# A change to a kernel

A Trainium2 kernel in raw Bass. Each change is traced through the code before it is run; then its result is given, and at the end why.

## The inputs

From the reference program:

~~~python
kernel_name = 'mk_gnn_resnorm_d2_gnn_r8_b3f411'
~~~

The reference program's inputs, by name, type and shape:

~~~text
x: float32 [6250, 128]
src: int32 [106250]
dst: int32 [106250]
edge_type_8: int32 [106250]
L0_gnn_W1: float32 [256, 128]
L0_gnn_b1: float32 [128]
L0_gnn_W2: float32 [128, 128]
L0_gnn_b2: float32 [128]
L0_gnn_gamma: float32 [128]
L0_gnn_beta: float32 [128]
L1_gnn_W1: float32 [8, 128, 128]
L1_gnn_root1: float32 [128, 128]
L1_gnn_b1: float32 [128]
L1_gnn_W2: float32 [8, 128, 128]
L1_gnn_root2: float32 [128, 128]
L1_gnn_b2: float32 [128]
L1_gnn_W3: float32 [8, 128, 128]
L1_gnn_root3: float32 [128, 128]
L1_gnn_b3: float32 [128]
L1_gnn_res_w: float32 [128, 128]
L1_gnn_res_b: float32 [128]
~~~

## The kernel

This version passes the check below. Parts that the changes do not touch are left out, as marked.

~~~python
from contextlib import ExitStack, nullcontext
import concourse.bass as bass
from concourse import mybir
ALU = mybir.AluOpType
ACT = mybir.ActivationFunctionType
AX = mybir.AxisListType
F32 = mybir.dt.float32
BF16 = mybir.dt.bfloat16
I32 = mybir.dt.int32
SP, DVE = mybir.EngineType.SP, mybir.EngineType.DVE
P = 128
WINDOW = 16
GROUP = 4
SLOTS = 4
CHUNK = 4 * P
BIG = 2.0 ** 100
SPLIT = 3
EPS = 1e-5
EXP_LIMIT = 30.0
def run_steps(engine, step, count, lag, unroll):
    first = 2 * unroll
    assert lag <= first
    stop = count - count % unroll
    for s in range(first):
        step(s, s % unroll)
    with engine.Fori(first // unroll, stop // unroll) as i:
        for phase in range(unroll):
            step(i * unroll + phase, phase)
    for s in range(stop, count + lag):
        step(s, s % unroll)
def active(s, lag, count):
    return not isinstance(s, int) or 0 <= s - lag < count
def later(s, n):
    return not isinstance(s, int) or s >= n
def build_gnn(nc, x, src, dst, edge_type, w1, b1, w2, b2, gamma, beta, conv_w, conv_root, conv_b, res_w, res_b, out):
    N, D = x.shape
    E = src.shape[0]
    R = conv_w[0].shape[0]
    LAYERS = len(conv_w)
    assert D == P and R * WINDOW == P
    UNIT = P * GROUP * SLOTS
    GROUPS = -(-E // UNIT) * SLOTS
    TILES = GROUPS * GROUP
    BLOCKS = -(-(TILES + GROUP * SLOTS) // P)
    COLS = BLOCKS * P
    CHUNKS = -(-N // CHUNK)
    NP = -(-N // P) * P
    LAST = NP - (CHUNKS - 1) * CHUNK
    assert NP >= N + WINDOW and LAST % P == 0 and CHUNKS % 2 == 1
# ... lines 50 to 56 stand in the diff
        sems = []
        def sb(name, shape, dt=F32):
            return ctx.enter_context(nc.sbuf_tensor(name, shape, dt))
        def sem(name):
            s = ctx.enter_context(nc.semaphore(name))
            sems.append(s)
            return s
        def dram(name, shape, dt=F32):
            return nc.dram_tensor(name, shape, dt).ap()
        p_tab = dram("p_tab", [NP * SPLIT, P], BF16)
        q_tab = dram("q_tab", [NP, P])
        h_tab = dram("h_tab", [NP, P])
        x1_tab = dram("x1_tab", [NP, P])
        rel_tab = dram("rel_tab", [COLS, P], BF16)
        reset_tab = dram("reset_tab", [COLS, P], BF16)
        fac_tab = dram("fac_tab", [NP, SPLIT * R], BF16)
        acc = sb("acc", [P, NP])
        res_buf = sb("res_buf", [P, max(NP, TILES * R)])
        type_hot = res_buf[:, 0:TILES * R].rearrange("p (t r) -> p t r", r=R)
        cnt = sb("cnt", [R, NP])
        ident = sb("ident", [P, P])
# ... lines 78 to 80 left out
        big_mat = sb("big_mat", [P, P])
# ... lines 82 to 87 left out
        w2m = sb("w2m", [P, P])
        cols = sb("cols", [P, 4 + LAYERS + 1])
        w_all = sb("w_all", [P, (LAYERS + 1) * R * P])
        root_all = sb("root_all", [P, (LAYERS + 1) * P])
        w_cur = sb("w_cur", [P, R * P])
# ... lines 93 to 101 left out
        keys = sb("keys", [P, COLS, 2])
# ... lines 103 to 109 left out
        rows = sb("rows", [P, SLOTS * GROUP, P])
        idx_stage = sb("idx_stage", [P, SLOTS * GROUP], I32)
        arena = sb("arena", [P, 9 * 1024])
        def carve():
            at = [0]
            def take(shape, dt=F32, parts=P):
# ... lines 116 to 119 left out
                v = arena[0:parts, at[0]:at[0] + words]
                at[0] += words
                assert at[0] <= 9 * 1024
                if dt != F32:
                    v = v.bitcast(dt)
                names = "abcd"[:len(shape)]
                if len(shape) > 1:
                    v = v.rearrange("p (" + " ".join(names) + ") -> p " + " ".join(names),
                                    **{names[k]: shape[k] for k in range(1, len(shape))})
                return v
            return take
        banks = [ctx.enter_context(nc.psum_tensor(f"bank{i}", [P, 512], F32)) for i in range(8)]
        chain = sem("chain")
        act_chain = sem("act_chain")
        landed = sem("landed")
        landed2 = [sem(f"landed2_{k}") for k in range(2)]
        landed3 = [sem(f"landed3_{k}") for k in range(2)]
        stored = [sem(f"stored_{k}") for k in range(2)]
# ... lines 138 to 143 stand in the diff
            "hot_ready", "z_done", "clamp_ready", "recip_ready", "g_ready"))
        m_done, scan_done, turned, turned_copied, select_ready, window_done, merged = (sem(n) for n in (
            "m_done", "scan_done", "turned", "turned_copied", "select_ready", "window_done", "merged"))
        stood = sem("stood")
        spread_ready, spread_done, z_copied, scaled = (sem(n) for n in (
            "spread_ready", "spread_done", "z_copied", "scaled"))
        def block_end():
            numbers = [s.num for s in sems]
            span = range(min(numbers), max(numbers) + 1)
            assert len(span) == len(sems)
            nc.gpsimd.dma_reset(span)
            nc.gpsimd.sem_clear(span)
            nc.all_engine_barrier()
        def stand(engine):
            engine.sem_inc(stood, 1)
        def linker(engine, semaphore):
            count = [0]
            def link(instruction):
                count[0] += 1
                instruction.then_inc(semaphore, 1)
                engine.wait_ge(semaphore, count[0])
# ... lines 165 to 174 left out
        with nc.Block() as block:
            @block.sync
            def _(sp):
# ... lines 178 to 187 left out
                sp.dma_start(w2m[:, :], w2).then_inc(landed2[0], 16)
                sp.dma_start(b1_rows[:, :], b1.rearrange("(a n) -> a n", a=1).to_broadcast([P, P])).then_inc(landed3[0], 16)
                with nc.allow_non_contiguous_dma("one value per partition"):
                    for k, vec in enumerate([b2, gamma, beta, res_b] + list(conv_b)):
                        sp.dma_start(cols[:, k:k + 1], vec.rearrange("(n a) -> n a", a=1)).then_inc(landed3[0], 16)
                for k in range(LAYERS):
                    sp.dma_start(w_all[:, k * R * P:(k + 1) * R * P].rearrange("p (r n) -> p r n", n=P),
# ... lines 195 to 198 left out
                sp.wait_ge(scan_done, 1)
# ... lines 200 to 223 left out
            def _(dve):
# ... lines 225 to 237 left out
                nc.vector.tensor_copy(lasts[:, :, 0:P - 1], starts[:, :, 1:P]).then_inc(scan_done, 1)
# ... lines 239 to 247 left out
                nc.vector.tensor_scalar(iota_split[:, :], iota_p[:, :], 0.0, None, ALU.mult).then_inc(hot_ready, 1)
                dve.wait_ge(z_done, 1)
# ... lines 250 to 279 left out
            def _(pe):
                pe.wait_ge(hot_ready, 1)
                for k in range(2):
                    last = nc.tensor.transpose(banks[0][0:1, k * P:(k + 1) * P], pair[:, k:k + 1], ident[:, :])
# ... lines 284 to 286 left out
                for n, table in enumerate((src_f, type_f, lasts)):
                    for a in range(BLOCKS):
                        last = nc.tensor.transpose(banks[1 + 2 * n + a // GROUP][:, (a % GROUP) * P:(a % GROUP + 1) * P],
# ... lines 290 to 298 left out
        def window_tables(sweeps=None, by_edge=False):
            def guard(engine):
                return engine.If(sweeps > 1) if sweeps is not None else nullcontext()
            with nc.Block() as block:
# ... lines 303 to 352 left out
                def _(pe):
                    with guard(pe):
                        pe.wait_ge(hot_ready, 1)
                        for a in range(BLOCKS):
                            nc.tensor.transpose(banks[a // GROUP][:, (a % GROUP) * P:(a % GROUP + 1) * P], rel[:, a, :],
                                                ident[:, :])
                            last = nc.tensor.transpose(banks[2 + a // GROUP][0:1, (a % GROUP) * P:(a % GROUP + 1) * P],
# ... lines 360 to 369 left out
        with nc.Block() as block:
# ... lines 371 to 397 left out
            def _(pe):
                def step(c, k):
                    if active(c, 0, CHUNKS):
                        n = width(c) // P
                        pe.wait_ge(landed2[k], (c // 2 + 1) * 16 if isinstance(c, int) else (c - k) * 8 + 16)
                        if later(c, 2):
                            pe.wait_ge(turned_copied, c - 1)
                        for t in range(n):
                            last = nc.tensor.transpose(banks[k][:, t * P:(t + 1) * P], x_ring[:, k, t, :], ident[:, :])
                        last.then_inc(turned, 1)
                    if active(c, 1, CHUNKS):
                        d, j = c - 1, (k + 1) % 2
                        n = width(d) // P
                        pe.wait_ge(turned_copied, d + 1)
# ... lines 412 to 414 left out
                        for t in range(n):
                            nc.tensor.matmul(banks[2 + j][:, t * P:(t + 1) * P], xt[:, j, t * P:(t + 1) * P],
                                             w_pq[:, 0:P], start=(t == 0), stop=True, skip_group_check=True)
                            last = nc.tensor.matmul(banks[4 + j][:, t * P:(t + 1) * P], xt[:, j, t * P:(t + 1) * P],
                                                    w_pq[:, P:2 * P], start=(t == 0), stop=True, skip_group_check=True)
                        last.then_inc(z_done, 1)
                run_steps(pe, step, CHUNKS, 1, 2)
            @block.scalar
            def _(act):
                def step(c, k):
                    if active(c, 0, CHUNKS):
                        w = width(c)
                        act.wait_ge(turned, c + 1)
                        if later(c, 2):
                            act.wait_ge(z_done, c - 1)
                        nc.scalar.copy(xt[:, k, 0:w], banks[k][:, 0:w]).then_inc(turned_copied, 1)
                    if active(c, 1, CHUNKS):
                        d, j = c - 1, (k + 1) % 2
                        n = width(d) // P
                        act.wait_ge(z_done, d + 1)
                        if later(d, 2):
                            act.wait_ge(stored2[j], (d // 2) * 16 if isinstance(d, int) else (d - j) * 8)
                        nc.scalar.copy(q_rows[:, j, 0:n, :], banks[4 + j][:, 0:n * P].rearrange("p (t d) -> p t d", d=P)).then_inc(z_copied, 1)
                run_steps(act, step, CHUNKS, 1, 2)
            @block.gpsimd
            def _(pool):
                pool.wait_ge(turned, CHUNKS - 2)
                pool.memset(x_ring[:, (CHUNKS - 1) % 2, 0, :], 0.0).then_inc(filled, 1)
            @block.vector
            def _(dve):
                dve.memset(acc[:, :], -BIG)
                dve.memset(cnt[:, :], 0.0)
                def step(c, k):
                    n = width(c) // P
                    left, parts = p_f[:, k, 0:n, :], p_parts[:, k, 0:n, :, :]
                    dve.wait_ge(z_done, c + 1)
                    if later(c, 2):
                        dve.wait_ge(stored[k], (c // 2) * 16 if isinstance(c, int) else (c - k) * 8)
                    link_at = c * 5
                    nc.vector.tensor_tensor(left, banks[2 + k][:, 0:n * P].rearrange("p (t d) -> p t d", d=P),
                                            b1_rows[:, None, :].to_broadcast([P, n, P]), ALU.add).then_inc(chain, 1)
# ... lines 456 to 464 left out
                    nc.vector.tensor_copy(parts[:, :, 2, :], left).then_inc(m_done, 1)
                run_steps(dve, step, CHUNKS, 0, 2)
        block_end()
        take = carve()
        rel_ring = take([SLOTS, GROUP * P], BF16, WINDOW * SPLIT)
        reset_ring = take([SLOTS, GROUP * P], BF16)
        p_ring = take([SLOTS * GROUP, P], BF16, WINDOW * SPLIT)
        hot = take([2, GROUP * P], BF16, WINDOW * SPLIT)
        zc = take([2, GROUP * P])
        er = take([2, GROUP * P])
        g_t = take([2, GROUP * P])
        scanned = take([2, GROUP * P])
        scanned_t = take([2, GROUP, P])
        select = take([2, GROUP, 2, WINDOW])
        rel_flat = rel_tab.rearrange("t e -> (t e)")
        reset_flat = reset_tab.rearrange("t e -> (t e)")
        def gather_rows(pool, table, reader_done):
            def body(i):
                for g in range(SLOTS):
                    pool.wait_ge(idx_ready, i * SLOTS + g + 1)
                    if not isinstance(i, int):
                        pool.wait_ge(reader_done, (i - 1) * SLOTS + g + 1)
                    stand(pool)
                    for t in range(g * GROUP, (g + 1) * GROUP):
                        pool.indirect_dma_start(rows[:, t, :], None, table,
                                                bass.IndirectOffsetOnAxis(ap=idx_stage[:, t:t + 1], axis=0)
                                                ).then_inc(row_landed[t], 16)
            body(0)
            with pool.Fori(1, GROUPS // SLOTS) as i:
                body(i)
        def stage_indices(act, s, k):
            stand(act)
            nc.scalar.copy(idx_stage[:, k * GROUP:(k + 1) * GROUP],
                           src_c[:, bass.ds(s * GROUP, GROUP)]).then_inc(idx_ready, 1)
        def rows_here(pe, s, k, t):
            pe.wait_ge(row_landed[k * GROUP + t], (s // SLOTS + 1) * 16 if isinstance(s, int) else (s - k) * 4 + 16)
        def tile_bases(engine, s):
            _, values = nc.values_load_multi_w_load_instructions(
                base_i[0:1, bass.ds(s * GROUP, GROUP)], engines=[engine], min_val=0, max_val=N,
                skip_runtime_bounds_check_because="the tables hold no base above N")
            return values
        def edge_sweep():
            with nc.Block() as block:
                @block.gpsimd
                def _(pool):
                    gather_rows(pool, q_tab, z_done)
# ... lines 511 to 657 stand in the diff
                                skip_runtime_bounds_check_because="the kernel works it out from spans of at most N")
        with nc.Fori(0, sweeps):
            edge_sweep()
            window_tables(sweeps, True)
        take = carve()
        nodes_ok = take([STAT])
        stats = take([N // STAT, 6])
        mv = take([8])
        factor = take([NP // P, R])
        factor_parts = take([NP // P, SPLIT, R], BF16)
        with nc.Block() as block:
            @block.sync
            def _(sp):
                sp.wait_ge(spread_ready, 1)
                with nc.allow_non_contiguous_dma("rows of 48 bytes"):
                    sp.dma_start(fac_tab.rearrange("(t p) m -> p t m", p=P),
# ... lines 674 to 676 left out
            def _(pe):
                for t in range(NP // P):
                    last = nc.tensor.transpose(banks[0][:, t * R:(t + 1) * R], cnt[:, t * P:(t + 1) * P], ident[0:R, 0:R])
                last.then_inc(turned, 1)
            @block.vector
            def _(dve):
                link = linker(dve, chain)
                dve.wait_ge(turned, 1)
                link(nc.vector.tensor_scalar(factor, banks[0][:, 0:NP // P * R].rearrange("p (t r) -> p t r", r=R),
                                             facts[:, 3:4], 1.0, ALU.mult, ALU.max))
# ... lines 687 to 693 left out
                def part(s, k):
                    here = acc[:, bass.ds(s * STAT, STAT)]
                    at = 2 * s
                    if later(s, 1):
                        dve.wait_ge(scaled, at + s)
                    nc.vector.tensor_scalar(nodes_ok, here, -BIG / 2, None, ALU.is_gt).then_inc(scaled, 1)
                    dve.wait_ge(scaled, at + s + 1)
                    nc.vector.scalar_tensor_tensor(out=here, in0=here, scalar=cols[:, 0:1], in1=nodes_ok, op0=ALU.add,
                                                   op1=ALU.mult).then_inc(scaled, 1)
                    dve.wait_ge(scaled, at + s + 2)
                    nc.vector.bn_stats(stats[:, bass.ds(s, 1), :], here).then_inc(scaled, 1)
# ... lines 705 to 709 left out
                nc.vector.tensor_scalar(mv[:, 2:3], mv[:, 1:2], EPS, None, ALU.add).then_inc(hot_ready, 1)
# ... lines 711 to 716 left out
            def _(act):
                act.wait_ge(hot_ready, 1)
# ... lines 719 to 733 left out
        def ln_stats_of(dve, k, n, at):
            for t in range(n):
                last = nc.vector.bn_stats(ln_stats[:, k, t, :], v_rows[:, k, t, :])
            last.then_inc(chain, 1)
            dve.wait_ge(chain, at + 1)
            stand(dve)
            for t in range(n):
                last = nc.vector.bn_aggr(ln_mv[:, k, t, :], ln_stats[:, k, t, :])
            last.then_inc(chain, 1)
            dve.wait_ge(chain, at + 2)
            nc.vector.tensor_scalar(ln_sd[:, k, 0:n], ln_mv[:, k, 0:n, 1], EPS, None, ALU.add).then_inc(hot_ready, 1)
        def ln_apply(dve, k, n, at):
            nc.vector.reciprocal(ln_sd[:, k, 0:n], ln_sd[:, k, 0:n]).then_inc(chain, 1)
            dve.wait_ge(chain, at)
            for t in range(n):
                last = nc.vector.tensor_scalar(x1_rows[:, k, t, :], v_rows[:, k, t, :], ln_mv[:, k, t, 0:1],
                                               ln_sd[:, k, t:t + 1], ALU.subtract, ALU.mult)
            last.then_inc(scaled, 1)
        def ln_root(act, k, n):
            nc.scalar.activation(ln_sd[:, k, 0:n], ln_sd[:, k, 0:n], ACT.Sqrt).then_inc(recip_ready, 1)
        def half16(c, k):
            return (c // 2) * 16 if isinstance(c, int) else (c - k) * 8
        with nc.Block() as block:
            @block.sync
            def _(sp):
                def step(c, k):
                    if active(c, 0, CHUNKS):
# ... lines 761 to 765 left out
                        else:
                            sp.dma_start(x_rows[:, k, :, :],
                                         x[bass.ds(c * CHUNK, CHUNK), :].rearrange("(t p) d -> p t d", p=P)).then_inc(landed2[k], 16)
                    if active(c, 2, CHUNKS):
# ... lines 770 to 772 left out
                        for table, done in ((h_tab, stored), (x1_tab, stored2)):
                            sp.dma_start(table[bass.ds(d * CHUNK, n * P), :].rearrange("(t p) d -> p t d", p=P),
                                         x1_rows[:, k, 0:n, :]).then_inc(done[k], 16)
# ... lines 776 to 780 left out
            def _(act):
                def step(c, k):
                    if active(c, 0, CHUNKS):
                        w = width(c)
                        if later(c, 2):
                            act.wait_ge(turned, c - 1)
                        nc.scalar.activation(y_t[:, k, 0:w], acc[:, bass.ds(c * CHUNK, w)], ACT.Identity,
                                             bias=norm[:, 1:2], scale=norm[:, 0:1]).then_inc(clamp_ready, 1)
                        act.wait_ge(hot_ready, c + 1)
                        ln_root(act, k, w // P)
                    if active(c, 1, CHUNKS):
                        d, j = c - 1, (k + 1) % 2
                        w = width(d)
                        act.wait_ge(m_done, d + 1)
                        if later(d, 2):
                            act.wait_ge(window_done, d - 1)
                        nc.scalar.copy(x1_t[:, j, 0:w], banks[2 + j][:, 0:w]).then_inc(turned_copied, 1)
                        act.wait_ge(window_done, d + 1)
                        stand(act)
                        nc.scalar.copy(acc[:, bass.ds(d * CHUNK, w)], banks[4 + j][:, 0:w]).then_inc(z_copied, 1)
# ... lines 801 to 804 left out
            def _(pe):
                def step(c, k):
                    if active(c, 0, CHUNKS):
                        n = width(c) // P
                        pe.wait_ge(clamp_ready, c + 1)
                        if later(c, 2):
                            pe.wait_ge(filled, c - 1)
                        for t in range(n):
                            last = nc.tensor.transpose(banks[k][:, t * P:(t + 1) * P], y_t[:, k, t * P:(t + 1) * P], ident[:, :])
                        last.then_inc(turned, 1)
                    if active(c, 1, CHUNKS):
# ... lines 816 to 818 left out
                        if later(d, 2):
                            pe.wait_ge(turned_copied, d - 1)
                        for t in range(w // P):
                            last = nc.tensor.transpose(banks[2 + j][:, t * P:(t + 1) * P], x1_rows[:, j, t, :], ident[:, :])
                        last.then_inc(m_done, 1)
                        pe.wait_ge(turned_copied, d + 1)
# ... lines 825 to 827 left out
                        nc.tensor.matmul(banks[6 + j][:, 0:w], resw_sb[:, :], x1_t[:, j, 0:w], start=True, stop=True
                                         ).then_inc(window_done, 1)
                run_steps(pe, step, CHUNKS, 1, 2)
            @block.vector
            def _(dve):
                def step(c, k):
                    n = width(c) // P
                    dve.wait_ge(turned, c + 1)
# ... lines 836 to 838 left out
                    nc.vector.tensor_tensor(v_rows[:, k, 0:n, :], banks[k][:, 0:n * P].rearrange("p (t d) -> p t d", d=P),
                                            x_rows[:, k, 0:n, :], ALU.add).then_inc(filled, 1)
                    dve.wait_ge(filled, c + 1)
                    ln_stats_of(dve, k, n, c * 3)
                    dve.wait_ge(recip_ready, c + 1)
                    if later(c, 2):
                        dve.wait_ge(stored[k], half16(c, k))
                        dve.wait_ge(stored2[k], half16(c, k))
                        dve.wait_ge(m_done, c - 1)
                    ln_apply(dve, k, n, c * 3 + 3)
                run_steps(dve, step, CHUNKS, 0, 2)
            @block.gpsimd
            def _(pool):
                pool.wait_ge(filled, CHUNKS - 2)
                pool.memset(x_rows[:, (CHUNKS - 1) % 2, 0, :], 0.0).then_inc(spread_ready, 1)
        block_end()
        take = carve()
        rel_ring16 = take([SLOTS, GROUP * P], BF16, WINDOW)
        fac_ring = take([SLOTS * GROUP, SPLIT * R], BF16, WINDOW)
        hot16 = take([2, GROUP * P], BF16, WINDOW)
        type_sel = take([2, GROUP, 1, R])
        fac_sel = take([2, GROUP, SPLIT * R])
# ... lines 861 to 867 stand in the diff
                def _(pool):
                    gather_rows(pool, h_tab, z_done)
                @block.sync
                def _(sp):
                    def step(s, k):
                        if later(s, SLOTS):
                            sp.wait_ge(m_done, s - SLOTS + 1)
                        sp.dma_start(rel_ring16[:, k, :], rel_flat[None, bass.ds(s * (GROUP * P), GROUP * P)]
                                     .to_broadcast([WINDOW, GROUP * P])).then_inc(side_landed[k], 16)
                        for t, b in enumerate(tile_bases(SP, s)):
                            sp.dma_start(fac_ring[:, k * GROUP + t, :], fac_tab[bass.ds(b, WINDOW), :]
# ... lines 879 to 886 stand in the diff
                        b = k % 2
                        if active(s, 0, GROUPS):
                            side_here(pe, s, k)
                            pe.wait_ge(hot_ready, s + 1)
                            if later(s, 2):
                                pe.wait_ge(scaled, s - 1)
                            for t in range(GROUP):
                                last = nc.tensor.matmul(banks[6 + b][:, t * SPLIT * R:(t + 1) * SPLIT * R],
                                                        hot16[:, b, t * P:(t + 1) * P], fac_ring[:, k * GROUP + t, :],
                                                        start=(t == 0), stop=True, skip_group_check=True)
                            last.then_inc(m_done, 1)
                        if active(s, 2, GROUPS):
                            j = s - 2
                            pe.wait_ge(select_ready, j + 1)
                            if later(j, 2):
                                pe.wait_ge(z_copied, j - 1)
                            for t in range(GROUP):
                                rows_here(pe, j, (k + 2) % SLOTS, t)
                                last = nc.tensor.matmul(banks[b][:, t * P:(t + 1) * P], rows[:, (k + 2) % SLOTS * GROUP + t, :],
                                                        onehot[:, b, t, :], start=(t == 0), stop=True, skip_group_check=True)
                            last.then_inc(z_done, 1)
                        if k % 2 and active(s, 4, GROUPS):
                            j, q = s - 4, k // 2
                            pe.wait_ge(z_copied, j + 1)
                            if later(j, 4):
                                pe.wait_ge(merged, (j - 3) * GROUP)
                            for r in range(R):
                                last = nc.tensor.matmul(banks[4 + q][:, 0:2 * GROUP * WINDOW].rearrange("p (t n) -> p t n", n=WINDOW),
                                                        w_cur[:, r * P:(r + 1) * P],
                                                        z_sb[:, q, :, r, :], start=(r == 0), stop=(r == R - 1))
                            last.then_inc(window_done, 2)
                    run_steps(pe, step, GROUPS, 4, SLOTS)
                @block.scalar
                def _(act):
                    for k in range(SLOTS):
                        stage_indices(act, k, k)
                    def step(s, k):
                        if active(s, 3, GROUPS):
                            j, q, half = s - 3, ((k + 1) % SLOTS) // 2, (k + 1) % 2
                            act.wait_ge(z_done, j + 1)
                            if later(j, 4):
                                act.wait_ge(window_done, j - 3 if half else j - 2)
                            nc.scalar.copy(z_sb[:, q, half * GROUP:(half + 1) * GROUP, :, :],
                                           banks[(k + 1) % 2][:, :].rearrange("p (t r n) -> p t r n", r=R, n=WINDOW)
                                           ).then_inc(z_copied, 1)
                            stage_indices(act, j + SLOTS, (k + 1) % SLOTS)
                    run_steps(act, step, GROUPS, 3, SLOTS)
                @block.vector
                def _(dve):
                    def step(s, k):
                        b, c = k % 2, (k + 1) % 2
                        if active(s, 0, GROUPS):
                            side_here(dve, s, k)
                            if later(s, 2):
                                dve.wait_ge(m_done, s - 1)
                            nc.vector.tensor_scalar(hot16[:, b, :], rel_ring16[:, k, :], iota_p[0:WINDOW, :], None,
                                                    ALU.is_equal).then_inc(hot_ready, 1)
                        if active(s, 6, GROUPS):
                            j, q = s - 6, 1 - k // 2
                            dve.wait_ge(window_done, j + 2 if k % 2 == 0 else j + 1)
                            for t, w in enumerate(tile_bases(DVE, j)):
                                if later(j, 1) or t:
                                    dve.wait_ge(merged, j * GROUP + t)
                                col = (b * GROUP + t) * WINDOW
                                nc.vector.tensor_tensor(acc[:, bass.ds(w, WINDOW)], acc[:, bass.ds(w, WINDOW)],
                                                        banks[4 + q][:, col:col + WINDOW], ALU.add).then_inc(merged, 1)
                        if active(s, 1, GROUPS):
                            j = s - 1
                            if later(j, 2):
                                dve.wait_ge(z_done, j - 1)
# ... lines 957 to 960 left out
                            dve.wait_ge(m_done, j + 1)
                            nc.vector.tensor_tensor(fac_sel[:, c, :, :].rearrange("p t (c r) -> p t c r", r=R),
                                                    banks[6 + c][:, 0:GROUP * SPLIT * R].rearrange("p (t c r) -> p t c r", c=SPLIT, r=R),
                                                    type_sel[:, c, :, :, :].to_broadcast([P, GROUP, SPLIT, R]),
                                                    ALU.mult).then_inc(scaled, 1)
                            dve.wait_ge(scaled, j + 1)
                            nc.vector.tensor_reduce(edge_fac[:, c, :], fac_sel[:, c, :, :], AX.X, ALU.add).then_inc(chain, 1)
                            dve.wait_ge(chain, j * 2 + 2)
                            for t in range(GROUP):
                                last = nc.vector.tensor_scalar(onehot[:, c, t, :], iota_row[:, :],
                                                               key_rn[:, bass.ds(j * GROUP + t, 1)], edge_fac[:, c, t:t + 1],
                                                               ALU.is_equal, ALU.mult)
                            last.then_inc(select_ready, 1)
# ... lines 974 to 979 left out
        def node_update(layer):
            with nc.Block() as block:
                @block.scalar
                def _(act):
                    nc.scalar.copy(root_cur[:, :], root_all[:, bass.ds((layer + 1) * P, P)]).then_inc(act_chain, 1)
                    def step(c, k):
                        if active(c, 0, CHUNKS):
                            w = width(c)
                            if later(c, 2):
                                act.wait_ge(g_ready, c - 1)
                            nc.scalar.activation(relu_t[:, k, 0:w], acc[:, bass.ds(c * CHUNK, w)], ACT.Relu,
                                                 bias=b_cur[:, :]).then_inc(clamp_ready, 1)
# ... lines 992 to 1022 left out
                def _(pe):
                    pe.wait_ge(act_chain, 1)
                    def step(c, k):
# ... lines 1026 to 1029 left out
                        for t in range(w // P):
                            last = nc.tensor.transpose(banks[k][:, t * P:(t + 1) * P], h_t[:, k, t * P:(t + 1) * P], ident[:, :])
# ... lines 1032 to 1124 left out
~~~

## The check

Each version is built for the chip and then run in the instruction-level simulator with its race detector on. The run must end, and the outputs must be finite and agree with the reference within bounds. A version can fail by a data race, a semaphore race, a deadlock, NaN or inf, wrong values, a read of memory that it has not written, or a refusal by the build. The simulator fills memory that was never written with NaN and refuses most reads of bytes that still belong to an earlier tile. The race detector takes semaphore waits and drains, with what follows from them, as order. Queue order serves between TensorE's matmuls and transposes, except in the row-tile case below; on another engine it does not order a compute instruction's write after an earlier compute instruction's read, whatever the distance. It also counts as data races, when nothing orders them, two engines on one PSUM bank and 32-partition quadrant, reads included; two matmuls from different row tiles of one tiling mode into one bank and quadrant; and two Pool instructions in which different Q7 cores both read or both write the same 16 partitions, the cores being counted from each operand's start partition. A wait on an engine's compute instruction covers its earlier compute instructions. Most reads of SBUF or PSUM bytes last written under another tensor's name are refused, padding included.

## Change 1, to the kernel above

~~~diff
--- before.py
+++ after.py
@@ -50,7 +50,8 @@
     PAD_DST = 2 * N
     MAX_STEPS = (N - 1) // WINDOW
     STAT = next(n for n in range(512, 0, -1) if N % n == 0)
-    SIDE = 16 * (2 + GROUP)
+    SIDE = 16 * (1 + GROUP)
+    HALF = 2 * GROUP * WINDOW
     def width(c):
         return (LAST if c == CHUNKS - 1 else CHUNK) if isinstance(c, int) else CHUNK
     with ExitStack() as ctx:
@@ -138,6 +139,7 @@
         stored2 = [sem(f"stored2_{k}") for k in range(2)]
         filled = sem("filled")
         row_landed = [sem(f"row_landed{t}") for t in range(SLOTS * GROUP)]
+        reset_landed = [sem(f"reset_landed{g}") for g in range(SLOTS // 2)]
         side_landed = [sem(f"side_landed{g}") for g in range(SLOTS)]
         idx_ready, gather_go = sem("idx_ready"), sem("gather_go")
         hot_ready, z_done, clamp_ready, recip_ready, g_ready = (sem(n) for n in (
@@ -511,147 +513,165 @@
                 @block.sync
                 def _(sp):
                     def step(s, k):
-                        if later(s, SLOTS):
-                            sp.wait_ge(scan_done, s - SLOTS + 1)
-                        sp.dma_start(rel_ring[:, k, :], rel_flat[None, bass.ds(s * (GROUP * P), GROUP * P)]
-                                     .to_broadcast([WINDOW * SPLIT, GROUP * P])).then_inc(side_landed[k], 16)
-                        sp.dma_start(reset_ring[:, k, :], reset_flat[None, bass.ds(s * (GROUP * P), GROUP * P)]
-                                     .to_broadcast([P, GROUP * P])).then_inc(side_landed[k], 16)
-                        for t, b in enumerate(tile_bases(SP, s)):
-                            sp.dma_start(p_ring[:, k * GROUP + t, :], p_tab[bass.ds(b * SPLIT, WINDOW * SPLIT), :]
-                                         ).then_inc(side_landed[k], 16)
-                    run_steps(sp, step, GROUPS, 0, SLOTS)
+                        if active(s, 0, GROUPS):
+                            if later(s, SLOTS):
+                                sp.wait_ge(z_done, s - SLOTS + 1)
+                            sp.dma_start(rel_ring[:, k, :], rel_flat[None, bass.ds(s * (GROUP * P), GROUP * P)]
+                                         .to_broadcast([WINDOW * SPLIT, GROUP * P])).then_inc(side_landed[k], 16)
+                            for t, b in enumerate(tile_bases(SP, s)):
+                                sp.dma_start(p_ring[:, k * GROUP + t, :], p_tab[bass.ds(b * SPLIT, WINDOW * SPLIT), :]
+                                             ).then_inc(side_landed[k], 16)
+                        if k % 2 == 0 and active(s, 2, GROUPS):
+                            j, q = s - 2, 1 - k // 2
+                            if later(j, SLOTS):
+                                sp.wait_ge(scan_done, j - 2)
+                            sp.dma_start(reset_ring[:, 2 * q:2 * q + 2, :], reset_flat[None, bass.ds(j * (GROUP * P), 2 * GROUP * P)]
+                                         .rearrange("a (g e) -> a g e", g=2).to_broadcast([P, 2, GROUP * P])
+                                         ).then_inc(reset_landed[q], 16)
+                    run_steps(sp, step, GROUPS, 2, SLOTS)
                 def side_here(engine, s, k):
                     engine.wait_ge(side_landed[k], (s // SLOTS + 1) * SIDE if isinstance(s, int) else (s - k) * (SIDE // SLOTS) + SIDE)
                 @block.tensor
                 def _(pe):
                     def step(s, k):
-                        b = k % 2
-                        if active(s, 0, GROUPS):
-                            side_here(pe, s, k)
-                            pe.wait_ge(hot_ready, s + 1)
-                            if later(s, 2):
-                                pe.wait_ge(g_ready, s - 1)
+                        b, c = k % 2, (k + 1) % 2
+                        if active(s, 5, GROUPS):
+                            j = s - 5
+                            pe.wait_ge(scan_done, j + 1)
+                            if later(j, 1):
+                                pe.wait_ge(turned_copied, j)
                             for t in range(GROUP):
-                                rows_here(pe, s, k, t)
-                                nc.tensor.matmul(banks[b][:, t * P:(t + 1) * P], rows[:, k * GROUP + t, :], ident[:, :],
-                                                 start=(t == 0), stop=False, skip_group_check=True)
-                                last = nc.tensor.matmul(banks[b][:, t * P:(t + 1) * P], p_ring[:, k * GROUP + t, :],
-                                                        hot[:, b, t * P:(t + 1) * P], start=False, stop=True,
-                                                        skip_group_check=True)
-                            last.then_inc(z_done, 1)
-                        if active(s, 2, GROUPS):
-                            pe.wait_ge(g_ready, s - 1)
-                            if later(s, 4):
-                                pe.wait_ge(scan_done, s - 3)
-                            nc.tensor.matmul(banks[2 + b][:, :], w2m[:, :], g_t[:, b, :], start=True, stop=True).then_inc(m_done, 1)
-                        if active(s, 4, GROUPS):
-                            pe.wait_ge(scan_done, s - 3)
-                            if later(s, 6):
-                                pe.wait_ge(turned_copied, s - 5)
-                            for t in range(GROUP):
-                                last = nc.tensor.transpose(banks[4 + b][:, t * P:(t + 1) * P],
-                                                           scanned[:, b, t * P:(t + 1) * P], ident[:, :])
+                                last = nc.tensor.transpose(banks[6][:, t * P:(t + 1) * P],
+                                                           scanned[:, c, t * P:(t + 1) * P], ident[:, :])
                             last.then_inc(turned, 1)
-                        if active(s, 5, GROUPS):
-                            c = (b + 1) % 2
-                            pe.wait_ge(select_ready, s - 4)
-                            pe.wait_ge(turned_copied, s - 4)
-                            if later(s, 7):
-                                pe.wait_ge(merged, (s - 6) * (2 * GROUP))
-                            best = banks[6 + c][:, 0:GROUP * WINDOW]
-                            nc.tensor.matmul(best.rearrange("p (t n) -> p t n", n=WINDOW), big_mat[:, :], select[:, c, :, 0, :], start=True, stop=False,
-                                             skip_group_check=True)
+                        if active(s, 6, GROUPS):
+                            j = s - 6
+                            pe.wait_ge(select_ready, j + 1)
+                            pe.wait_ge(turned_copied, j + 1)
+                            if later(j, 2):
+                                pe.wait_ge(merged, (j - 1) * (2 * GROUP))
+                            at = b * HALF
+                            best = banks[7][:, at:at + GROUP * WINDOW]
+                            nc.tensor.matmul(best.rearrange("p (t n) -> p t n", n=WINDOW), big_mat[:, :], select[:, b, :, 0, :],
+                                             start=True, stop=False, skip_group_check=True)
                             nc.tensor.matmul(best, negbig_row[:, :], ones_row[0:1, 0:GROUP * WINDOW], start=False,
                                              stop=False, skip_group_check=True)
                             for t in range(GROUP):
-                                nc.tensor.matmul(best[:, t * WINDOW:(t + 1) * WINDOW], scanned_t[:, c, t, :],
-                                                 select[:, c, t, 0, :], start=False, stop=True, skip_group_check=True)
+                                nc.tensor.matmul(best[:, t * WINDOW:(t + 1) * WINDOW], scanned_t[:, b, t, :],
+                                                 select[:, b, t, 0, :], start=False, stop=True, skip_group_check=True)
                                 last = nc.tensor.matmul(
-                                    banks[6 + c][0:R, (GROUP + t) * WINDOW:(GROUP + t + 1) * WINDOW],
-                                    type_now[:, c, t, :], select[:, c, t, 1, :], start=False, stop=True,
+                                    banks[7][0:R, at + (GROUP + t) * WINDOW:at + (GROUP + t + 1) * WINDOW],
+                                    type_now[:, b, t, :], select[:, b, t, 1, :], start=False, stop=True,
                                     skip_group_check=True)
                             last.then_inc(window_done, 1)
-                    run_steps(pe, step, GROUPS, 5, SLOTS)
+                        if active(s, 1, GROUPS):
+                            j, slot = s - 1, (k + 3) % SLOTS
+                            side_here(pe, j, slot)
+                            pe.wait_ge(hot_ready, j + 1)
+                            if later(j, SLOTS):
+                                pe.wait_ge(g_ready, j - 3)
+                            for t in range(GROUP):
+                                rows_here(pe, j, slot, t)
+                                nc.tensor.matmul(banks[slot][:, t * P:(t + 1) * P], rows[:, slot * GROUP + t, :], ident[:, :],
+                                                 start=(t == 0), stop=False, is_transpose=True, skip_group_check=True)
+                                last = nc.tensor.matmul(banks[slot][:, t * P:(t + 1) * P], p_ring[:, slot * GROUP + t, :],
+                                                        hot[:, c, t * P:(t + 1) * P], start=False, stop=True,
+                                                        skip_group_check=True)
+                            last.then_inc(z_done, 1)
+                        if active(s, 3, GROUPS):
+                            j = s - 3
+                            pe.wait_ge(g_ready, j + 1)
+                            if later(j, 2):
+                                pe.wait_ge(scan_done, j - 1)
+                            nc.tensor.matmul(banks[4 + c][:, :], w2m[:, :], g_t[:, c, :], start=True, stop=True).then_inc(m_done, 1)
+                    run_steps(pe, step, GROUPS, 6, SLOTS)
                 @block.scalar
                 def _(act):
                     nc.scalar.preload_act_table_set("natural_log_exp_and_others")
                     for k in range(SLOTS):
                         stage_indices(act, k, k)
                     def step(s, k):
-                        if active(s, 1, GROUPS):
-                            b = (k + 1) % 2
-                            act.wait_ge(clamp_ready, s)
-                            if later(s, 3):
-                                act.wait_ge(g_ready, s - 2)
+                        b, c = k % 2, (k + 1) % 2
+                        if active(s, 2, GROUPS):
+                            act.wait_ge(z_done, s - 1)
+                            stage_indices(act, s - 2 + SLOTS, (k + 2) % SLOTS)
+                        if active(s, 5, GROUPS):
+                            j = s - 5
+                            act.wait_ge(turned, j + 1)
+                            if later(j, 2):
+                                act.wait_ge(window_done, j - 1)
+                            nc.scalar.copy(scanned_t[:, c, :, :], banks[6][:, :].rearrange("p (t d) -> p t d", d=P)
+                                           ).then_inc(turned_copied, 1)
+                        if active(s, 2, GROUPS):
+                            j = s - 2
+                            act.wait_ge(clamp_ready, j + 1)
+                            if later(j, 2):
+                                act.wait_ge(g_ready, j - 1)
                             now = er[:, b, :]
-                            done = (s - 1) * 3
                             nc.scalar.activation(now, zc[:, b, :], ACT.Exp).then_inc(act_chain, 1)
-                            act.wait_ge(act_chain, done + 1)
+                            act.wait_ge(act_chain, j * 3 + 1)
                             nc.scalar.activation(now, now, ACT.Square, bias=1.0).then_inc(act_chain, 1)
-                            act.wait_ge(act_chain, done + 2)
+                            act.wait_ge(act_chain, j * 3 + 2)
                             nc.scalar.activation(now, now, ACT.Ln, bias=1.0).then_inc(act_chain, 1)
-                            act.wait_ge(act_chain, done + 3)
+                            act.wait_ge(act_chain, j * 3 + 3)
                             nc.scalar.activation(now, now, ACT.Exp, scale=-1.0).then_inc(recip_ready, 1)
-                            act.wait_ge(z_done, s)
-                            stage_indices(act, s + (SLOTS - 1), (k + SLOTS - 1) % SLOTS)
-                        if active(s, 4, GROUPS):
-                            b = k % 2
-                            act.wait_ge(turned, s - 3)
-                            if later(s, 6):
-                                act.wait_ge(window_done, s - 5)
-                            nc.scalar.copy(scanned_t[:, b, :, :], banks[4 + b][:, :].rearrange("p (t d) -> p t d", d=P)
-                                           ).then_inc(turned_copied, 1)
-                    run_steps(act, step, GROUPS, 4, SLOTS)
+                    run_steps(act, step, GROUPS, 5, SLOTS)
                 @block.vector
                 def _(dve):
                     def step(s, k):
                         b, c = k % 2, (k + 1) % 2
+                        if active(s, 2, GROUPS):
+                            j = s - 2
+                            dve.wait_ge(z_done, j + 1)
+                            if later(j, 2):
+                                dve.wait_ge(recip_ready, j - 1)
+                            nc.vector.tensor_scalar(zc[:, b, :], banks[(k + 2) % SLOTS][:, :], EXP_LIMIT, None, ALU.min
+                                                    ).then_inc(clamp_ready, 1)
+                        if active(s, 3, GROUPS):
+                            j = s - 3
+                            dve.wait_ge(recip_ready, j + 1)
+                            if later(j, 2):
+                                dve.wait_ge(m_done, j - 1)
+                            nc.vector.scalar_tensor_tensor(out=g_t[:, c, :], in0=er[:, c, :], scalar=-0.5,
+                                                           in1=banks[(k + 1) % SLOTS][:, :], op0=ALU.add, op1=ALU.mult
+                                                           ).then_inc(g_ready, 1)
+                        if active(s, 4, GROUPS):
+                            j, q = s - 4, k // 2
+                            dve.wait_ge(m_done, j + 1)
+                            dve.wait_ge(reset_landed[q], (j // SLOTS + 1) * 16 if isinstance(j, int) else (j - k) * 4 + 16)
+                            if later(j, 2):
+                                dve.wait_ge(turned, j - 1)
+                            nc.vector.tensor_tensor_scan(scanned[:, b, :], reset_ring[:, k, :], banks[4 + b][:, :],
+                                                         0.0, ALU.add, ALU.max).then_inc(scan_done, 1)
                         if active(s, 0, GROUPS):
                             side_here(dve, s, k)
                             if later(s, 2):
                                 dve.wait_ge(z_done, s - 1)
                             nc.vector.tensor_scalar(hot[:, b, :], rel_ring[:, k, :], iota_split[0:WINDOW * SPLIT, :], None,
                                                     ALU.is_equal).then_inc(hot_ready, 1)
-                        if active(s, 3, GROUPS):
-                            dve.wait_ge(m_done, s - 2)
-                            if later(s, 5):
-                                dve.wait_ge(turned, s - 4)
-                            nc.vector.tensor_tensor_scan(scanned[:, c, :], reset_ring[:, (k + 1) % SLOTS, :], banks[2 + c][:, :],
-                                                         0.0, ALU.add, ALU.max).then_inc(scan_done, 1)
-                        if active(s, 1, GROUPS):
-                            dve.wait_ge(z_done, s)
-                            if later(s, 3):
-                                dve.wait_ge(recip_ready, s - 2)
-                            nc.vector.tensor_scalar(zc[:, c, :], banks[c][:, :], EXP_LIMIT, None, ALU.min).then_inc(clamp_ready, 1)
-                        if active(s, 2, GROUPS):
-                            dve.wait_ge(recip_ready, s - 1)
-                            if later(s, 4):
-                                dve.wait_ge(m_done, s - 3)
-                            nc.vector.scalar_tensor_tensor(out=g_t[:, b, :], in0=er[:, b, :], scalar=-0.5, in1=banks[b][:, :],
-                                                           op0=ALU.add, op1=ALU.mult).then_inc(g_ready, 1)
-                        if active(s, 4, GROUPS):
-                            if later(s, 6):
-                                dve.wait_ge(window_done, s - 5)
-                            first = (s - 4) * GROUP
-                            nc.vector.tensor_copy(type_now[:, b, :, :], type_hot[:, bass.ds(first, GROUP), :])
+                        if active(s, 5, GROUPS):
+                            j = s - 5
+                            if later(j, 2):
+                                dve.wait_ge(window_done, j - 1)
+                            nc.vector.tensor_copy(type_now[:, c, :, :], type_hot[:, bass.ds(j * GROUP, GROUP), :])
                             nc.vector.tensor_tensor(
-                                select[:, b, :, :, :],
+                                select[:, c, :, :, :],
                                 iota_row[:, None, None, 0:WINDOW].to_broadcast([P, GROUP, 2, WINDOW]),
-                                keys[:, bass.ds(first, GROUP), :, None].to_broadcast([P, GROUP, 2, WINDOW]),
+                                keys[:, bass.ds(j * GROUP, GROUP), :, None].to_broadcast([P, GROUP, 2, WINDOW]),
                                 ALU.is_equal).then_inc(select_ready, 1)
-                        if active(s, 6, GROUPS):
-                            dve.wait_ge(window_done, s - 5)
-                            at = (s - 6) * (2 * GROUP)
-                            for t, w in enumerate(tile_bases(DVE, s - 6)):
-                                if later(s, 7) or t:
+                        if active(s, 7, GROUPS):
+                            j = s - 7
+                            dve.wait_ge(window_done, j + 1)
+                            at, col = j * (2 * GROUP), c * HALF
+                            for t, w in enumerate(tile_bases(DVE, j)):
+                                if later(j, 1) or t:
                                     dve.wait_ge(merged, at + 2 * t)
                                 nc.vector.tensor_tensor(acc[:, bass.ds(w, WINDOW)], acc[:, bass.ds(w, WINDOW)],
-                                                        banks[6 + b][:, t * WINDOW:(t + 1) * WINDOW], ALU.max).then_inc(merged, 1)
+                                                        banks[7][:, col + t * WINDOW:col + (t + 1) * WINDOW], ALU.max).then_inc(merged, 1)
                                 nc.vector.tensor_tensor(cnt[:, bass.ds(w, WINDOW)], cnt[:, bass.ds(w, WINDOW)],
-                                                        banks[6 + b][0:R, (GROUP + t) * WINDOW:(GROUP + t + 1) * WINDOW],
+                                                        banks[7][0:R, col + (GROUP + t) * WINDOW:col + (GROUP + t + 1) * WINDOW],
                                                         ALU.add).then_inc(merged, 1)
-                    run_steps(dve, step, GROUPS, 6, SLOTS)
+                    run_steps(dve, step, GROUPS, 7, SLOTS)
             block_end()
         type_now = take([2, GROUP, R])
         sweeps = nc.values_load(passes_i[0:1, 0:1], min_val=1, max_val=P * (MAX_STEPS + 1),
@@ -861,7 +881,6 @@
         edge_fac = take([2, GROUP])
         onehot = take([2, GROUP, P])
         z_sb = take([2, 2 * GROUP, R, WINDOW])
-        CONV_SIDE = 16 * (1 + GROUP)
         def conv_sweep():
             with nc.Block() as block:
                 @block.gpsimd
@@ -879,8 +898,8 @@
                                          ).then_inc(side_landed[k], 16)
                     run_steps(sp, step, GROUPS, 0, SLOTS)
                 def side_here(engine, s, k):
-                    engine.wait_ge(side_landed[k], (s // SLOTS + 1) * CONV_SIDE if isinstance(s, int)
-                                   else (s - k) * (CONV_SIDE // SLOTS) + CONV_SIDE)
+                    engine.wait_ge(side_landed[k], (s // SLOTS + 1) * SIDE if isinstance(s, int)
+                                   else (s - k) * (SIDE // SLOTS) + SIDE)
                 @block.tensor
                 def _(pe):
                     def step(s, k):
~~~

### Trace

1. Inventory of the diff.
 - Constants: `SIDE` falls from 96 to 80; `HALF = 2*GROUP*WINDOW` = 128 columns.
 - Semaphores: two new ones, `reset_landed[0..1]`.
 - SP: `rel_ring` and `p_ring` now wait on `z_done`; `reset_ring` is loaded in pairs, two steps later.
 - PE: reordered. Scan transposes go to bank 6, window matmuls to halves of bank 7, z to banks 0-3 with `is_transpose=True` on the row matmul, and m to banks 4-5.
 - ACT: index staging, then the `scanned_t` copy, then the exp chain.
 - DVE: clamp, g, scan, hot, select, merge; lag 7.
 - Conv sweep: `CONV_SIDE` becomes `SIDE`.

2. Side counts. Each edge slot gets one rel DMA and four p DMAs, so 5*16 = 80 = `SIDE`. For a loop step the wait is (s-k)*20+80; s=8, k=0 gives 240, three fills. The conv sweep also has one rel and four fac DMAs, and the removed constant was 16*(1+4) = 80. The counts agree.

3. Reset pairs.
 - SP step 2 has k=2, j=0, q=0 and fills slots 0,1. Step 4 has k=0, j=2, q=1 and fills slots 2,3. Step 6 has j=4, q=0 and waits `scan_done` 2, which covers groups 0 and 1, the last readers of those slots.
 - DVE group j=s-4 reads slot k and waits `reset_landed[k//2]`. For j=0 or 1 that is q=0 at 16; for j=4 it is 32. In the loop, (j-k)*4+16 with s=8, k=0, j=4 gives 32.
 - GROUPS is a multiple of four, so the last pair starts at GROUPS-2, at step GROUPS, inside lag 2. One DMA is outstanding per semaphore, because the next fill of a half follows scans that waited on the previous one. No reset read is early.

4. Can rel or p slots be overwritten early? SP step s waits `z_done` s-3, so z of group s-4 is complete. That z needed `hot_ready` s-3, so the DVE read of `rel_ring` is complete too. At s=4 the wait is 1, group 0. Closed.

5. z banks.
 - Group j=s-1 uses slot (k+3)%4 = j%4. Group 4 rewrites bank 0 after `g_ready` 1, and g of group 0 is the last reader of bank 0. The clamp of group 0 precedes it through `recip_ready`.
 - Clamp with j=s-2 reads bank (k+2)%4 = j%4, and g with j=s-3 reads (k+1)%4 = j%4.
 - `hot[:, c]` has parity s-1, which matches. Its rewrite at DVE step s waits `z_done` s-1, covering group s-2.

6. Does the transposing row matmul still accumulate? `rows` and `ident` are F32 and the output is F32, so nothing is written narrow. The Trainium skill's PSUM page says an fp32 PE transpose sets the written bits, while 1- and 2-byte ones do not accumulate. At t=0 `start` clears the bank's bits; at t=1..3 the row write finds clear bits and overwrites, and the `p_ring` matmul adds to it. Values stand. The printed lines do not show a builder rule against the flag.

7. m, scan and transposes.
 - m with j=s-3 writes bank 4+j%2 after `scan_done` j-1, so group j-2 has been scanned. The scan with j=s-4 reads 4+b, the same parity.
 - `scanned[:, b]` is rewritten after `turned` j-1, which covers group j-2.
 - Bank 6 is single: the transpose of group j waits `turned_copied` j, so the ACT copy of group j-1 is complete. ACT and PE are ordered there.
 - `scanned_t`, `select` and `type_now` of group j wait `window_done` j-1, covering group j-2, their last reader in that parity.

8. Does the order of blocks form a cycle?
 - PE step s needs scan s-5 and select s-6, both by DVE step s-1; the `scanned_t` copy of s-6 from ACT step s-1; hot s-1 from DVE step s-1; and g s-3 from DVE step s.
 - DVE step s reaches that g after z s-2 (PE step s-1) and recip s-3 (ACT step s-1). Its scan s-4 needs m s-4, from PE step s-1.
 - ACT step s needs `turned` for s-5 (PE step s, before its g wait) and clamp s-2 (DVE step s).
 - ACT stages group s+2 after z s-2, as gathers require. Staging ends at index GROUPS+3.
 - Every edge goes backwards in this order, so no cycle appears. Lag 7 fits within the eight peeled steps.

9. Bank 7: does anything separate the two halves in time?
 - PE group j=s-6 writes at `at = b * HALF`: group 0 columns 0-127, group 1 columns 128-255, group 2 columns 0-127.
 - Its release is `if later(j, 2): pe.wait_ge(merged, (j - 1) * (2 * GROUP))`. Group 1 has no merged wait; group 2 waits 8, covering group 0 only.
 - DVE merges j=s-7 after `dve.wait_ge(window_done, j + 1)` and reads `banks[7][:, col + ...]`. The merge of group 0 is DVE step 7, after `window_done` 1. PE writes window group 1 at PE step 7. Columns differ, but bank and partitions are the same.

10. Can another wait order that pair?
 - PE window 1 waits `select_ready` 2 (DVE step 6) and `turned_copied` 2 (ACT step 6). Just before it, the transpose of group 2 waits `scan_done` 3, a scan from DVE step 6. None covers the merge of group 0, which comes last in DVE step 7.
 - The other direction: before merge 0, DVE step 7 waits `z_done` 6 (PE step 6), `recip_ready` 5 (ACT step 6), `m_done` 4 (PE step 6), `reset_landed[1]` 16, `turned` 2 (PE step 6), `side_landed`, `z_done` 6 and `window_done` 1. Window 1 belongs to PE step 7, signalling `window_done` 2, and none of these implies it.
 - A middle trip is the same: window 9 waits `merged` 64, groups 0-7, while merge 8 takes 65-72 and waits only `window_done` 9. At the end, window GROUPS-1 and merge GROUPS-2 are equally free.
 - The skill's PSUM page says a TensorE write and a VectorE read in one bank and quadrant collide even at disjoint columns. The old banks 6 and 7 kept these neighbours apart.

11. Would the clearing by `start=True` on bank 7 spoil the other half? It clears bits, not data, and group j-1 has finished all its matmuls in PE order. Its sums stay intact, so values alone do not fail here.

12. Weighing. Rings, counters and step order hold. The bank-7 pair is unordered by semaphores for every adjacent group from PE step 7 and DVE step 7 on, and the check counts it as a race. The remaining doubt is the builder's view of `is_transpose`, and nothing printed counts against that flag. The forecast is a PSUM bank conflict between window matmuls and merges.

Verdict before the run: it fails with a data race (chance of passing: 5 in 100).

### Result

The version failed with a data race.

~~~text
PsumBankConflict: PSUM bank conflict (core 0): DVE READ(bank7) and the earlier PE WRITE(bank7) both use PSUM bank 7, partitions 0-31, and nothing orders them: the earlier instruction is PE instruction #268 and engine DVE is only synchronized with PE instructions through #255.
Prior Instruction I-1667 :  PE Matmult out=[dt.float32@bank7_set+176:[[512, 128], [1, 16]]] in=[dt.float32@arena_set+8928:[[9216, 128], [1, 16]], dt.float32@arena_set+8576:[[9216, 128], [1, 128]]] start_tensor_calc=False stop_tensor_calc=True tile_size=(128, 128) tile_position=(0, 0) 
Current Instruction I-2378 : DVE TensorTensor out=[dt.float32@acc_set:R[DVE_tmp_2381][[6272, 128], [1, 16]]] in=[dt.float32@acc_set:R[DVE_tmp_2381][[6272, 128], [1, 16]], dt.float32@bank7_set:[[512, 128], [1, 16]]] op=AluOpType.max  update:S[merged]++1
~~~

## Trying a fix

Steps 9 and 10 found this. PE instruction #268, I-1667, writes offset 176, which is 128 + 3*16: group 1's `best` at t=3. DVE's I-2378 reads columns 0-15, group 0's first merge, synchronized with PE only through #255. Window j needs merge j-1 complete.

~~~diff
--- before.py
+++ after.py
@@ -549,6 +549,6 @@
                             pe.wait_ge(select_ready, j + 1)
                             pe.wait_ge(turned_copied, j + 1)
-                            if later(j, 2):
-                                pe.wait_ge(merged, (j - 1) * (2 * GROUP))
+                            if later(j, 1):
+                                pe.wait_ge(merged, j * (2 * GROUP))
                             at = b * HALF
                             best = banks[7][:, at:at + GROUP * WINDOW]
~~~

Window j now follows the eight merges of group j-1, and that merge already follows window j-1, so bank 7 has one user at a time. The new risk is a cycle: PE step s waits for the end of DVE step s. That DVE step needs only PE and ACT results of step s-1, so none closes. A fault hidden behind the first message, in the z or scan ordering, remains a small doubt. Chance of passing: 90 in 100.

The patched version passed the check.

The pass confirms that window j after merge j-1 removes the bank-7 conflict without a deadlock; the patched version was not run on a chip. It cures the fault, and gives up the overlap of window j+1 with merge j. Two window banks would keep it, if a bank were freed. The forecast's "needs only PE and ACT results of step s-1" is false: DVE step s also waits `side_landed` and `reset_landed`, filled by SP.

## Why change 1 failed

The check counts PSUM use by bank and 32-partition quadrant, not by columns, and the skill's PSUM page gives the same rule. The kernel before the change alternated banks 6 and 7 for the windows, so a release covering groups up to j-2 was enough.

A chip would be harmed when the two overlap: the same page measured `PSUM_COLLISION` with status 1004 and wrong data in colliding reads, at disjoint columns too. Not run here.

The trace in hindsight. Steps 9 and 10 decided it. One false detail stands in step 10: merge 8 "waits only `window_done` 9". It also waits `merged` 64, 66, 68 and 70 for its four tiles; these are DVE's own increments and order nothing against window 9, so the finding holds. Step 6's doubt about the builder and `is_transpose=True` is settled: the failing version was built and reached the simulator, and the patched version keeps the flag and passes with values within bounds. Step 11 is borne out as far as the simulator goes: the patched version keeps both halves in bank 7 and its values agree. It does not test a clear while the other half is still to be merged, because each window now follows the previous merge; that part rests on the skill's PSUM page.

To carry over. When double-buffered PSUM results are packed from two banks into column halves of one, recheck each release wait that covers only the group two back: PE writing one half and DVE reading the other now need an order, because the conflict goes by bank and 32-partition quadrant.
